# A change to a kernel

A Trainium2 kernel in raw Bass. Each change is traced through the code before it is run; then its result is given, and at the end why.

## The inputs

The reference program's inputs, by name, type and shape:

~~~text
r_dense_features: float32 [512, 128]
ids: int32 [512, 26]
tbl_0: float32 [1250, 128]
tbl_1: float32 [12500, 128]
tbl_2: float32 [12500, 128]
tbl_3: float32 [1250, 128]
tbl_4: float32 [1250, 128]
tbl_5: float32 [125000, 128]
tbl_6: float32 [12500, 128]
tbl_7: float32 [12500, 128]
tbl_8: float32 [1000, 128]
tbl_9: float32 [12500, 128]
tbl_10: float32 [1250, 128]
tbl_11: float32 [1000, 128]
tbl_12: float32 [1250, 128]
tbl_13: float32 [1250, 128]
tbl_14: float32 [1000, 128]
tbl_15: float32 [1000, 128]
tbl_16: float32 [1000, 128]
tbl_17: float32 [12500, 128]
tbl_18: float32 [1250, 128]
tbl_19: float32 [12500, 128]
tbl_20: float32 [12500, 128]
tbl_21: float32 [1000, 128]
tbl_22: float32 [1000, 128]
tbl_23: float32 [1000, 128]
tbl_24: float32 [1250, 128]
tbl_25: float32 [1000, 128]
W_top1: float32 [607, 512]
b_top1: float32 [512]
W_top2: float32 [512, 256]
b_top2: float32 [256]
W_top3: float32 [256, 1]
~~~

## The kernel

This version passes the check below.

~~~python
from contextlib import ExitStack
import numpy as np
import concourse.bass as bass
from concourse import mybir
P = 128
TABLES = 26
SLOTS = TABLES + 1
SIDE = SLOTS - 1
QUAD = 32
PER_BANK = 4
PARTS = 3
ONE_HOT = [23, 22, 21, 16, 15, 14]
LOOKUP_P = 125
LOOKUP_CHUNKS = 8
BUFFERS = 3
TILE_GROUPS = [(0, 4), (4, 8), (8, 12), (12, 15), (18, 22), (25, 27)]
HALF_GROUPS = [(1, 9), (9, 15), (18, 22), (25, 27)]
GATHERED = [slot for group in HALF_GROUPS for slot in range(*group)]
assert sorted([0] + GATHERED + [f + 1 for f in ONE_HOT]) == list(range(SLOTS))
KEPT = [(0, 4, 4), (4, 8, 8), (8, 12, 12), (12, 16, 16), (16, 20, 20),
        (20, 22, 22), (22, 24, 24), (24, 25, 26), (25, 26, 26)]
KEPT_BY_VECTOR = 5
KEPT_SPLIT = KEPT[KEPT_BY_VECTOR][0]
KEPT_AT = np.cumsum([0] + [(stop - start) * width for start, stop, width in KEPT]).tolist()
PAIR_BLOCKS = KEPT_AT[-1] // P
assert KEPT_AT[-1] == PAIR_BLOCKS * P
F32 = mybir.dt.float32
BF16 = mybir.dt.bfloat16
F16 = mybir.dt.float16
I32 = mybir.dt.int32
ALU = mybir.AluOpType
ACT = mybir.ActivationFunctionType
class Span:
    def __init__(self, tile, half=None):
        self.tile, self.half = tile, half
        self.partitions = slice(0, P) if half is None else slice(half * P // 2, (half + 1) * P // 2)
        self.size = self.partitions.stop - self.partitions.start
        self.samples = slice(tile * P + self.partitions.start, tile * P + self.partitions.stop)
        self.quads = range(self.partitions.start // QUAD, self.partitions.stop // QUAD)
        groups = TILE_GROUPS if half is None else HALF_GROUPS
        self.groups = [(0, 1)] * (half == 0) + groups
def spans_of(batch):
    tiles = batch // P
    return [Span(t) for t in range(tiles - 1)] + [Span(tiles - 1, half) for half in (0, 1)]
WHOLE_LOOKUPS = len(ONE_HOT) - 2
ORDER = """
    busy 50, lookup 0, lookup 1, lookup 2, lookup 3,
    turn 0.0, turn 0.1, lookup 4, turn 0.2, turn 0.3, lookup 5, turn 0.4, turn 0.5, late 4.0, late 4.1,
    gram 0, turn 1.0, turn 1.1, late 4.2, pairs 0, dense 0, layer1 0, turn 1.2, layer2 0,
    turn 1.3, turn 1.4, turn 1.5, layer3 0, late 5.0,
    gram 1, turn 2.0, turn 2.1, late 5.1, pairs 1, dense 1, layer1 1, turn 2.2, layer2 1,
    turn 2.3, turn 2.4, turn 2.5, layer3 1, late 5.2,
    gram 2, turn 3.0, turn 3.1, turn 3.2, pairs 2, dense 2, layer1 2, turn 3.3, layer2 2, turn 3.4, busy 10,
    layer3 2, busy 10,
    gram 3, turn 4.0, turn 4.1, pairs 3, busy 10, turn 4.2, dense 3, busy 8, turn 4.3, busy 6,
    gram 4, busy 30, pairs 4, busy 8, layer1 3, busy 6, layer2 3, layer3 3
"""
def steps_in(order):
    for step in order.split(","):
        what, which = step.split()
        first, _, second = which.partition(".")
        yield what, int(first), int(second or 0)
def gathers_of(spans):
    for u, span in enumerate(spans):
        step = 1 if span.half is None else 2
        for place in range(0, len(GATHERED), step):
            yield u, GATHERED[place:place + step]
def dlrm_tower(nc, dense, ids_and_bases, ids_by_table, constants, tables, lookup_bases, w_pairs, w_dense,
               b1, w2, b2, w3, y):
    batch = dense.shape[0]
    hidden1, hidden2 = w_pairs.shape[2], w2.shape[2]
    TILES = batch // P
    UNITS1 = hidden1 // P
    UNITS2 = hidden2 // P
    H1_HALF = UNITS1 // 2
    SPANS = spans_of(batch)
    STEPS = list(steps_in(ORDER))
    GATHERS = list(gathers_of(SPANS))
    LATE_SAMPLES = slice(batch // 2, batch)
    EARLY_SAMPLES = [slice(0, batch if i < WHOLE_LOOKUPS else LATE_SAMPLES.start) for i in range(len(ONE_HOT))]
    SPANS_TO = [sum(span.tile <= t for span in SPANS) for t in range(TILES)]
    TURN = {(u, g): i for i, (u, g) in enumerate((u, g) for what, u, g in STEPS if what == "turn")}
    with ExitStack() as ctx:
        def sb(name, shape, dt=F32):
            return ctx.enter_context(nc.sbuf_tensor(name, shape, dt))
        def psum(name, shape):
            return ctx.enter_context(nc.psum_tensor(name, shape, F32))
        def sem(name):
            return ctx.enter_context(nc.semaphore(name))
        ids_sb = sb("ids_sb", [P, 2, len(GATHERS)], I32)
        row_at = sb("row_at", [P, len(GATHERS)], I32)
        dense_sb = sb("dense_sb", [P, TILES, P])
        rows = sb("rows", [P, len(GATHERS), P])
        constants_sb = sb("constants_sb", [P, P + LOOKUP_CHUNKS])
        eye = constants_sb[:, 0:P]
        row_numbers = constants_sb[:, P:P + LOOKUP_CHUNKS]
        features = sb("features", [P, batch, SLOTS])
        ids_spread = sb("ids_spread", [P, len(ONE_HOT), batch], I32)
        ids_half = sb("ids_half", [P, 2, batch], F16)
        table_sb = sb("table_sb", [P, 2, LOOKUP_CHUNKS * P])
        table_parts = sb("table_parts", [P, BUFFERS, PARTS, LOOKUP_CHUNKS * P], BF16)
        table_rest = sb("table_rest", [P, LOOKUP_CHUNKS * P])
        chosen = sb("chosen", [P, BUFFERS, LOOKUP_CHUNKS, batch], BF16)
        zeros = sb("zeros", [P, P], BF16)
        products = sb("products", [P, SIDE, QUAD])
        kept = sb("kept", [P, 2, PAIR_BLOCKS * P])
        pairs = sb("pairs", [P, 2, PAIR_BLOCKS, P])
        w_pairs_sb = sb("w_pairs_sb", [P, PAIR_BLOCKS, hidden1])
        w_dense_sb = sb("w_dense_sb", [P, 2, hidden1])
        w_dense_sum = sb("w_dense_sum", [P, hidden1])
        b1_sb = sb("b1_sb", [P, UNITS1])
        w2_sb = sb("w2_sb", [P, UNITS1, hidden2])
        b2_sb = sb("b2_sb", [P, UNITS2])
        w3_sb = sb("w3_sb", [P, UNITS2])
        h1 = sb("h1", [P, UNITS1, P])
        h2 = sb("h2", [P, UNITS2, P])
        y_sb = sb("y_sb", [P, TILES])
        turned_ps = [psum(f"turned_ps{i}", [P, PER_BANK * P]) for i in range(2)]
        gram_ps = psum("gram_ps", [P, 2, QUAD * QUAD // 2])
        gram = gram_ps[:, :, :].rearrange("p b (s m) -> p (b s) m", m=QUAD)
        lookup_ps = [gram_ps[:, i, :] for i in range(2)]
        pairs_ps = psum("pairs_ps", [P, PAIR_BLOCKS, P])
        h1_ps = [psum(f"h1_ps{i}", [P, UNITS1 // 2, P]) for i in range(2)]
        h2_ps = h1_ps[0][:, 0:UNITS2, :]
        y_ps = h1_ps[1][:, 0, 0:1]
        late_bank = psum("late_bank", [P, PER_BANK * P])
        late_ps = late_bank[:, 0:batch - LATE_SAMPLES.start]
        idle_ps = late_bank[:, PER_BANK * P - P:PER_BANK * P]
        ids_in = sem("ids_in")
        constants_in = sem("constants_in")
        dense_in = sem("dense_in")
        w1_in = sem("w1_in")
        w_rest_in = sem("w_rest_in")
        ids_spread_in = [sem(f"ids_spread_in{i}") for i in range(len(ONE_HOT))]
        table_in = [sem(f"table_in{i}") for i in range(2)]
        gathered = [[sem(f"gathered_{u}_{g}") for g in range(len(span.groups))] for u, span in enumerate(SPANS)]
        row_at_done = sem("row_at_done")
        zeros_set = sem("zeros_set")
        ids_halved = sem("ids_halved")
        chosen_done = sem("chosen_done")
        hi_done = sem("hi_done")
        rest_done = sem("rest_done")
        mid_done = sem("mid_done")
        lo_done = sem("lo_done")
        looked_up = sem("looked_up")
        lookup_copied = sem("lookup_copied")
        looked_up_late = sem("looked_up_late")
        late_copied = sem("late_copied")
        w_dense_summed = sem("w_dense_summed")
        turned = sem("turned")
        features_act = sem("features_act")
        features_dve = sem("features_dve")
        gram_done = sem("gram_done")
        products_done = sem("products_done")
        kept_dve = sem("kept_dve")
        kept_act = sem("kept_act")
        pairs_turned = sem("pairs_turned")
        pairs_copied = sem("pairs_copied")
        h1_done = sem("h1_done")
        h1_relu_act = sem("h1_relu_act")
        h1_relu_dve = sem("h1_relu_dve")
        h2_done = sem("h2_done")
        h2_relu = sem("h2_relu")
        y_done = sem("y_done")
        y_copied = sem("y_copied")
        y_out = sem("y_out")
        def load_table(queue, i):
            first = lookup_bases[i]
            by_partition = tables[first:first + LOOKUP_P * LOOKUP_CHUNKS, :].rearrange("(p c) d -> p (c d)", p=LOOKUP_P)
            for lo, hi in ((0, 112), (112, LOOKUP_P)):
                queue.dma_start(table_sb[lo:hi, i % 2, :], by_partition[lo:hi, :]).then_inc(table_in[i % 2], 16)
        def load_ids_spread(queue, i):
            queue.dma_start(ids_spread[:, i, :],
                            ids_by_table[i:i + 1, :].to_broadcast([P, batch])).then_inc(ids_spread_in[i], 16)
        def rows_of(u, slots):
            return len(slots) * SPANS[u].size
        def group_of(u, slot):
            return next(g for g, (first, stop) in enumerate(SPANS[u].groups) if first <= slot < stop)
        def blocks(u, g):
            first, stop = SPANS[u].groups[g]
            dense_block = [dense_sb[:, SPANS[u].tile, :]] if first == 0 else []
            return dense_block + [rows[0:rows_of(v, slots), i, :] for i, (v, slots) in enumerate(GATHERS)
                                  if v == u and first <= slots[0] < stop]
        def copy_of_turned(u, g):
            first, stop = SPANS[u].groups[g]
            if SPANS[u].half == 0 and first == 0:
                samples = slice(SPANS[u].tile * P, (SPANS[u].tile + 1) * P)
            else:
                samples = SPANS[u].samples
            size = samples.stop - samples.start
            here = turned_ps[TURN[u, g] % 2][:, 0:(stop - first) * size]
            return (features[:, samples, first:stop].rearrange("d s f -> d f s"),
                    here.rearrange("d (f s) -> d f s", s=size))
        def kept_run(u, run):
            start, stop, width = KEPT[run]
            out = kept[SPANS[u].partitions, u % 2, KEPT_AT[run]:KEPT_AT[run + 1]]
            return out.rearrange("s (m n) -> s m n", n=width), products[SPANS[u].partitions, start:stop, 0:width]
        def copies(count, parity):
            return (count + 1 - parity) // 2
        block = ctx.enter_context(nc.Block())
        @block.sync
        def _(sp):
            sp.dma_start(ids_sb[:, :, :], ids_and_bases).then_inc(ids_in, 16)
            load_ids_spread(sp, 0)
            sp.dma_start(constants_sb[:, :], constants).then_inc(constants_in, 16)
            load_table(sp, 1)
            load_ids_spread(sp, 1)
            sp.dma_start(dense_sb[:, :, :], dense.rearrange("(t p) d -> p t d", p=P)).then_inc(dense_in, 16)
            for i in range(2, len(ONE_HOT)):
                load_ids_spread(sp, i)
                sp.wait_ge(rest_done, i - 1)
                load_table(sp, i)
            sp.dma_start(w_dense_sb[:, :, :], w_dense).then_inc(w1_in, 16)
            sp.dma_start(w_pairs_sb[:, :, :], w_pairs).then_inc(w1_in, 16)
            sp.dma_start(b1_sb[:, :], b1).then_inc(w_rest_in, 16)
            sp.dma_start(w2_sb[:, :, :], w2).then_inc(w_rest_in, 16)
            sp.dma_start(b2_sb[:, :], b2).then_inc(w_rest_in, 16)
            sp.dma_start(w3_sb[:, :], w3).then_inc(w_rest_in, 16)
            sp.wait_ge(y_copied, TILES)
            sp.dma_start(y, y_sb[:, :]).then_inc(y_out, 16)
            sp.wait_ge(y_out, 16)
        @block.gpsimd
        def _(pool):
            pool.wait_ge(row_at_done, 1)
            for i, (u, slots) in enumerate(GATHERS):
                n = rows_of(u, slots)
                pool.indirect_dma_start(
                    out=rows[0:n, i, :], out_offset=None, in_=tables,
                    in_offset=bass.IndirectOffsetOnAxis(ap=row_at[0:n, i:i + 1], axis=0),
                ).then_inc(gathered[u][group_of(u, slots[0])], 16)
        @block.tensor
        def _(pe):
            def lookup_part(out, i, part, samples, as_chosen=False):
                for c in range(LOOKUP_CHUNKS):
                    if as_chosen:
                        pe.wait_ge(chosen_done, i * LOOKUP_CHUNKS + c + 1)
                    last = nc.tensor.matmul(
                        out, table_parts[0:LOOKUP_P, i % BUFFERS, part, c * P:(c + 1) * P],
                        chosen[0:LOOKUP_P, i % BUFFERS, c, samples],
                        start=part == 0 and c == 0, stop=part == PARTS - 1 and c == LOOKUP_CHUNKS - 1)
                return last
            def lookup(i):
                if i >= 2:
                    pe.wait_ge(lookup_copied, i - 1)
                samples = EARLY_SAMPLES[i]
                for part, ready in enumerate((hi_done, mid_done, lo_done)):
                    pe.wait_ge(ready, i + 1)
                    last = lookup_part(lookup_ps[i % 2][:, samples], i, part, samples, as_chosen=part == 0)
                last.then_inc(looked_up, 1)
            def late_lookup(i, part):
                if i > WHOLE_LOOKUPS and part == 0:
                    pe.wait_ge(late_copied, i - WHOLE_LOOKUPS)
                last = lookup_part(late_ps, i, part, LATE_SAMPLES)
                if part == PARTS - 1:
                    last.then_inc(looked_up_late, 1)
            def turn(u, g):
                i = TURN[u, g]
                if i == 0:
                    pe.wait_ge(constants_in, 16)
                    pe.wait_ge(dense_in, 16)
                gathers = sum(v == u and group_of(u, slots[0]) == g for v, slots in GATHERS)
                if gathers:
                    pe.wait_ge(gathered[u][g], 16 * gathers)
                if i >= 2:
                    pe.wait_ge((features_act, features_dve)[i % 2], copies(i, i % 2))
                for k, block_in in enumerate(blocks(u, g)):
                    n = block_in.shape[0]
                    last = nc.tensor.transpose(turned_ps[i % 2][:, k * P:k * P + n], block_in, eye[0:n, 0:n])
                last.then_inc(turned, 1)
            def gram_of(u):
                span = SPANS[u]
                groups = 1 + max(TURN[u, g] for g in range(len(span.groups)))
                pe.wait_ge(features_act, copies(groups, 0))
                pe.wait_ge(features_dve, copies(groups, 1))
                if u == 0:
                    pe.wait_ge(lookup_copied, len(ONE_HOT))
                if LATE_SAMPLES.start == span.samples.start:
                    pe.wait_ge(late_copied, len(ONE_HOT) - WHOLE_LOOKUPS)
                if u >= 1:
                    pe.wait_ge(products_done, 2 * (u - (span.half == 1)))
                for j in range(QUAD):
                    for q in span.quads:
                        sample = span.tile * P + q * QUAD + j
                        last = nc.tensor.matmul(
                            gram[q * QUAD:q * QUAD + SIDE, j, 0:SIDE],
                            features[:, sample, 0:SIDE], features[:, sample, 1:SLOTS],
                            start=True, stop=True)
                last.then_inc(gram_done, 1)
            def turn_pairs(u):
                own = SPANS[u].partitions
                if u >= 1:
                    pe.wait_ge(pairs_copied, u)
                pe.wait_ge(kept_act, u + 1)
                pe.wait_ge(kept_dve, u + 1)
                for k in range(PAIR_BLOCKS):
                    last = nc.tensor.transpose(pairs_ps[:, k, own], kept[own, u % 2, k * P:(k + 1) * P], eye[own, own])
                last.then_inc(pairs_turned, 1)
            def layer1_dense(t):
                if t == 0:
                    pe.wait_ge(w1_in, 32)
                    pe.wait_ge(w_dense_summed, 1)
                else:
                    pe.wait_ge(h2_relu, t)
                    pe.wait_ge(y_copied, t)
                for c in range(UNITS1):
                    nc.tensor.matmul(h1_ps[c // H1_HALF][:, c % H1_HALF, :], w_dense_sum[:, c * P:(c + 1) * P],
                                     features[:, t * P:(t + 1) * P, 0], start=c % H1_HALF == 0, stop=False,
                                     skip_group_check=True)
            def layer1(t):
                pe.wait_ge(pairs_copied, SPANS_TO[t])
                for c in range(UNITS1):
                    for k in range(PAIR_BLOCKS):
                        last = nc.tensor.matmul(h1_ps[c // H1_HALF][:, c % H1_HALF, :],
                                                w_pairs_sb[:, k, c * P:(c + 1) * P], pairs[:, t % 2, k, :],
                                                start=False, stop=k == PAIR_BLOCKS - 1, skip_group_check=True)
                    if c % H1_HALF == H1_HALF - 1:
                        last.then_inc(h1_done, 1)
            def layer2(t):
                if t == 0:
                    pe.wait_ge(w_rest_in, 64)
                for half, ready in enumerate((h1_relu_act, h1_relu_dve)):
                    pe.wait_ge(ready, t + 1)
                    for c in range(UNITS2):
                        for k in range(half * H1_HALF, (half + 1) * H1_HALF):
                            last = nc.tensor.matmul(h2_ps[:, c, :], w2_sb[:, k, c * P:(c + 1) * P],
                                                    h1[:, k, :], start=c == 0 and k == 0,
                                                    stop=k == UNITS1 - 1, skip_group_check=True)
                last.then_inc(h2_done, 1)
            def layer3(t):
                pe.wait_ge(h2_relu, t + 1)
                for k in range(UNITS2):
                    last = nc.tensor.matmul(y_ps, h2[:, k, :], w3_sb[:, k:k + 1],
                                            start=k == 0, stop=k == UNITS2 - 1)
                last.then_inc(y_done, 1)
            def stay_busy(products):
                pe.wait_ge(zeros_set, 1)
                for _ in range(products):
                    nc.tensor.matmul(idle_ps, zeros[:, :], zeros[:, :], start=True, stop=True)
            for what, t, g in STEPS:
                if what == "lookup":
                    lookup(t)
                elif what == "late":
                    late_lookup(t, g)
                elif what == "dense":
                    layer1_dense(t)
                elif what == "busy":
                    stay_busy(t)
                elif what == "turn":
                    turn(t, g)
                elif what == "gram":
                    gram_of(t)
                elif what == "pairs":
                    turn_pairs(t)
                elif what == "layer1":
                    layer1(t)
                elif what == "layer2":
                    layer2(t)
                else:
                    layer3(t)
        @block.scalar
        def _(act):
            load_table(act, 0)
            def prepare(i):
                b = i % BUFFERS
                act.wait_ge(ids_spread_in[i], 16)
                if i >= 2:
                    act.wait_ge(chosen_done, (i - 1) * LOOKUP_CHUNKS)
                nc.scalar.activation(ids_half[0:LOOKUP_P, i % 2, :], ids_spread[0:LOOKUP_P, i, :],
                                     ACT.Copy).then_inc(ids_halved, 1)
                act.wait_ge(table_in[i % 2], 32 * (i // 2 + 1))
                if i >= BUFFERS:
                    act.wait_ge(looked_up, i - BUFFERS + 1)
                nc.scalar.activation(table_parts[0:LOOKUP_P, b, 0, :], table_sb[0:LOOKUP_P, i % 2, :],
                                     ACT.Copy).then_inc(hi_done, 1)
                act.wait_ge(rest_done, i + 1)
                nc.scalar.activation(table_parts[0:LOOKUP_P, b, 1, :], table_rest[0:LOOKUP_P, :],
                                     ACT.Copy).then_inc(mid_done, 1)
            prepare(0)
            prepare(1)
            for what, t, g in STEPS:
                if what == "lookup":
                    if t + 2 < len(ONE_HOT):
                        prepare(t + 2)
                    act.wait_ge(looked_up, t + 1)
                    samples = EARLY_SAMPLES[t]
                    nc.scalar.activation(features[:, samples, ONE_HOT[t] + 1], lookup_ps[t % 2][:, samples],
                                         ACT.Copy).then_inc(lookup_copied, 1)
                elif what == "late" and g == PARTS - 1:
                    act.wait_ge(looked_up_late, t - WHOLE_LOOKUPS + 1)
                    nc.scalar.activation(features[:, LATE_SAMPLES, ONE_HOT[t] + 1], late_ps,
                                         ACT.Copy).then_inc(late_copied, 1)
                elif what == "turn" and TURN[t, g] % 2 == 0:
                    act.wait_ge(turned, TURN[t, g] + 1)
                    out, here = copy_of_turned(t, g)
                    nc.scalar.activation(out, here, ACT.Copy).then_inc(features_act, 1)
                elif what == "gram":
                    act.wait_ge(products_done, 2 * t + 1)
                    if t >= 2:
                        act.wait_ge(pairs_turned, t - 1)
                    for run in range(KEPT_BY_VECTOR, len(KEPT)):
                        out, part = kept_run(t, run)
                        last = nc.scalar.activation(out, part, ACT.Copy)
                    last.then_inc(kept_act, 1)
                elif what == "pairs":
                    own, tile = SPANS[t].partitions, SPANS[t].tile
                    act.wait_ge(pairs_turned, t + 1)
                    if tile >= 2:
                        act.wait_ge(h1_done, 2 * (tile - 1))
                    nc.scalar.activation(pairs[:, tile % 2, :, own], pairs_ps[:, :, own],
                                         ACT.Copy).then_inc(pairs_copied, 1)
                elif what == "layer1":
                    if t == 0:
                        act.wait_ge(w_rest_in, 64)
                    else:
                        act.wait_ge(h2_done, t)
                    act.wait_ge(h1_done, 2 * t + 1)
                    for c in range(H1_HALF):
                        last = nc.scalar.activation(h1[:, c, :], h1_ps[0][:, c, :], ACT.Relu, bias=b1_sb[:, c:c + 1])
                    last.then_inc(h1_relu_act, 1)
                elif what == "layer2":
                    if t >= 1:
                        act.wait_ge(y_done, t)
                    act.wait_ge(h2_done, t + 1)
                    for c in range(UNITS2):
                        last = nc.scalar.activation(h2[:, c, :], h2_ps[:, c, :], ACT.Relu, bias=b2_sb[:, c:c + 1])
                    last.then_inc(h2_relu, 1)
                elif what == "layer3":
                    act.wait_ge(y_done, t + 1)
                    nc.scalar.activation(y_sb[:, t:t + 1], y_ps, ACT.Copy).then_inc(y_copied, 1)
        @block.vector
        def _(dve):
            def choose(i, chunks):
                dve.wait_ge(ids_halved, i + 1)
                if i == 0:
                    dve.wait_ge(constants_in, 16)
                if i >= BUFFERS:
                    dve.wait_ge(looked_up, i - BUFFERS + 1)
                for c in chunks:
                    nc.vector.tensor_scalar(chosen[0:LOOKUP_P, i % BUFFERS, c, :], ids_half[0:LOOKUP_P, i % 2, :],
                                            row_numbers[0:LOOKUP_P, c:c + 1], None,
                                            ALU.is_equal).then_inc(chosen_done, 1)
            def leave_rest(i):
                dve.wait_ge(hi_done, i + 1)
                if i >= 1:
                    dve.wait_ge(lo_done, i)
                nc.vector.tensor_tensor(table_rest[0:LOOKUP_P, :], table_sb[0:LOOKUP_P, i % 2, :],
                                        table_parts[0:LOOKUP_P, i % BUFFERS, 0, :], ALU.subtract).then_inc(rest_done, 1)
            def prepare(i):
                early = LOOKUP_CHUNKS // 2 if i == 0 else 0
                if early:
                    choose(i, range(early))
                leave_rest(i)
                choose(i, range(early, LOOKUP_CHUNKS))
                dve.wait_ge(mid_done, i + 1)
                nc.vector.tensor_tensor(table_parts[0:LOOKUP_P, i % BUFFERS, 2, :], table_rest[0:LOOKUP_P, :],
                                        table_parts[0:LOOKUP_P, i % BUFFERS, 1, :], ALU.subtract).then_inc(lo_done, 1)
            nc.vector.memset(zeros[:, :], 0.0).then_inc(zeros_set, 1)
            dve.wait_ge(ids_in, 16)
            nc.vector.tensor_tensor(row_at[:, :], ids_sb[:, 0, :], ids_sb[:, 1, :], ALU.add).then_inc(row_at_done, 1)
            prepare(0)
            prepare(1)
            for what, t, g in STEPS:
                if what == "lookup":
                    if t + 2 < len(ONE_HOT):
                        prepare(t + 2)
                    elif t + 2 == len(ONE_HOT):
                        dve.wait_ge(w1_in, 32)
                        nc.vector.tensor_tensor(w_dense_sum[:, :], w_dense_sb[:, 0, :], w_dense_sb[:, 1, :],
                                                ALU.add).then_inc(w_dense_summed, 1)
                elif what == "turn" and TURN[t, g] % 2 == 1:
                    dve.wait_ge(turned, TURN[t, g] + 1)
                    out, here = copy_of_turned(t, g)
                    nc.vector.tensor_copy(out, here).then_inc(features_dve, 1)
                elif what == "gram":
                    dve.wait_ge(gram_done, t + 1)
                    if t >= 1:
                        dve.wait_ge(kept_act, t)
                        dve.wait_ge(kept_dve, t)
                    own = SPANS[t].partitions
                    for cols in (slice(KEPT_SPLIT, SIDE), slice(0, KEPT_SPLIT)):
                        nc.vector.transpose(products[own, cols, :],
                                            gram[own, :, cols].rearrange("p s m -> p m s")).then_inc(products_done, 1)
                    dve.wait_ge(products_done, 2 * t + 2)
                    if t >= 2:
                        dve.wait_ge(pairs_turned, t - 1)
                    for run in range(KEPT_BY_VECTOR):
                        out, part = kept_run(t, run)
                        last = nc.vector.tensor_copy(out, part)
                    last.then_inc(kept_dve, 1)
                elif what == "layer1":
                    if t == 0:
                        dve.wait_ge(w_rest_in, 64)
                    else:
                        dve.wait_ge(h2_done, t)
                    dve.wait_ge(h1_done, 2 * t + 2)
                    for c in range(H1_HALF, UNITS1):
                        last = nc.vector.tensor_scalar(h1[:, c, :], h1_ps[1][:, c - H1_HALF, :],
                                                       b1_sb[:, c:c + 1], 0.0, ALU.add, ALU.max)
                    last.then_inc(h1_relu_dve, 1)
def pairs_weights(w_top1, first_pair):
    out = np.zeros((PAIR_BLOCKS * P, w_top1.shape[1]), w_top1.dtype)
    at = 0
    for start, stop, width in KEPT:
        for m in range(start, stop):
            for n in range(width):
                if n <= m:
                    out[at] = w_top1[first_pair + n * SLOTS - n * (n + 1) // 2 + m - n]
                at += 1
    return out.reshape(PAIR_BLOCKS, P, -1).transpose(1, 0, 2)
def kernel(**inputs):
    import concourse.bacc as bacc
    from concourse.bass_utils import run_bass_kernel_spmd
    a = {name: np.asarray(value) for name, value in inputs.items()}
    batch, dim = a["r_dense_features"].shape
    w1 = a["W_top1"]
    n_pairs = SLOTS * (SLOTS - 1) // 2
    def units_on_partitions(w):
        return w.reshape(w.shape[0] // P, P, -1).transpose(1, 0, 2)
    spans = spans_of(batch)
    bases = np.cumsum([0] + [a[f"tbl_{f}"].shape[0] for f in range(TABLES)])
    gathers = list(gathers_of(spans))
    ids_and_bases = np.zeros((P, 2, len(gathers)), np.int32)
    for i, (u, slots) in enumerate(gathers):
        for k, slot in enumerate(slots):
            here = slice(k * spans[u].size, (k + 1) * spans[u].size)
            ids_and_bases[here, 0, i] = a["ids"][spans[u].samples, slot - 1]
            ids_and_bases[here, 1, i] = bases[slot - 1]
    laid = {
        "dense": a["r_dense_features"],
        "ids_and_bases": ids_and_bases,
        "ids_by_table": a["ids"][:, ONE_HOT].T,
        "constants": np.concatenate([np.eye(P), np.arange(P * LOOKUP_CHUNKS).reshape(P, LOOKUP_CHUNKS)],
                                    axis=1).astype(np.float32),
        "tables": np.concatenate([a[f"tbl_{f}"] for f in range(TABLES)]),
        "w_pairs": pairs_weights(w1, dim),
        "w_dense": np.stack([w1[:dim], w1[dim + n_pairs:]], axis=1),
        "b1": a["b_top1"].reshape(-1, P).T,
        "w2": units_on_partitions(a["W_top2"]),
        "b2": a["b_top2"].reshape(-1, P).T,
        "w3": units_on_partitions(a["W_top3"])[:, :, 0],
    }
    laid = {name: np.ascontiguousarray(value) for name, value in laid.items()}
    nc = bacc.Bacc("TRN2", target_bir_lowering=False, num_devices=1)
    d = {name: nc.dram_tensor(name, v.shape, mybir.dt.from_np(v.dtype), kind="ExternalInput").ap()
         for name, v in laid.items()}
    y = nc.dram_tensor("y", [P, batch // P], F32, kind="ExternalOutput").ap()
    assert all(a[f"tbl_{f}"].shape[0] == LOOKUP_P * LOOKUP_CHUNKS for f in ONE_HOT)
    dlrm_tower(nc, d["dense"], d["ids_and_bases"], d["ids_by_table"], d["constants"],
               d["tables"], [int(bases[f]) for f in ONE_HOT],
               d["w_pairs"], d["w_dense"], d["b1"], d["w2"], d["b2"], d["w3"], y)
    result = run_bass_kernel_spmd(nc, [laid], core_ids=[0])
    return result.results[0]["y"].T.reshape(batch, 1)
~~~

## The check

Each version is built for the chip and then run in the instruction-level simulator with its race detector on. The run must end, and the outputs must be finite and agree with the reference within bounds. A version can fail by a data race, a semaphore race, a deadlock, NaN or inf, wrong values, a read of memory that it has not written, or a refusal by the build. The simulator fills memory that was never written with NaN and refuses most reads of bytes that still belong to an earlier tile. The race detector takes semaphore waits and drains, with what follows from them, as order. Queue order serves between TensorE's matmuls and transposes, except in the row-tile case below; on another engine it does not order a compute instruction's write after an earlier compute instruction's read, whatever the distance. It also counts as data races, when nothing orders them, two engines on one PSUM bank and 32-partition quadrant, reads included; two matmuls from different row tiles of one tiling mode into one bank and quadrant; and two Pool instructions in which different Q7 cores both read or both write the same 16 partitions, the cores being counted from each operand's start partition. A wait on an engine's compute instruction covers its earlier compute instructions. Most reads of SBUF or PSUM bytes last written under another tensor's name are refused, padding included.

## Change 1, to the kernel above

~~~diff
--- before.py
+++ after.py
@@ -47,13 +47,13 @@
     busy 50, lookup 0, lookup 1, lookup 2, lookup 3,
     turn 0.0, turn 0.1, lookup 4, turn 0.2, turn 0.3, lookup 5, turn 0.4, turn 0.5, late 4.0, late 4.1,
     gram 0, turn 1.0, turn 1.1, late 4.2, pairs 0, dense 0, layer1 0, turn 1.2, layer2 0,
-    turn 1.3, turn 1.4, turn 1.5, layer3 0, late 5.0,
+    turn 1.3, turn 1.4, layer3 0, turn 1.5, late 5.0,
     gram 1, turn 2.0, turn 2.1, late 5.1, pairs 1, dense 1, layer1 1, turn 2.2, layer2 1,
-    turn 2.3, turn 2.4, turn 2.5, layer3 1, late 5.2,
-    gram 2, turn 3.0, turn 3.1, turn 3.2, pairs 2, dense 2, layer1 2, turn 3.3, layer2 2, turn 3.4, busy 10,
-    layer3 2, busy 10,
-    gram 3, turn 4.0, turn 4.1, pairs 3, busy 10, turn 4.2, dense 3, busy 8, turn 4.3, busy 6,
-    gram 4, busy 30, pairs 4, busy 8, layer1 3, busy 6, layer2 3, layer3 3
+    turn 2.3, turn 2.4, late 5.2, layer3 1, turn 2.5, busy 5,
+    gram 2, turn 3.0, turn 3.1, dense 2, pairs 2, layer1 2, turn 3.2, layer2 2, turn 3.3, busy 8,
+    layer3 2, turn 3.4, busy 5,
+    gram 3, turn 4.0, dense 3, busy 20, pairs 3, turn 4.1, busy 30, turn 4.2, busy 8, turn 4.3, busy 6,
+    gram 4, busy 36, pairs 4, busy 10, layer1 3, busy 6, layer2 3, busy 16, layer3 3
 """
 def steps_in(order):
     for step in order.split(","):
~~~

### Trace

1. The one hunk edits only `ORDER`, which drives the PE, ACT and DVE loops alike.
- Line 4: `layer3 0` moves before `turn 1.5` (`y_ps`, `turned_ps`).
- Line 6: `late 5.2` before `layer3 1`, `turn 2.5` after it, `busy 5` added (`late_bank`).
- Lines 7-8: `dense 2` before `pairs 2`; `turn 3.2`, `3.3`, `3.4` move later (`h1_ps`, `pairs_ps`).
- Line 9: `dense 3` before `pairs 3`; `turn 4.1` after it; busy steps added.
- Line 10: busy counts change, `busy 16` added before `layer3 3`.

2. Shapes. `layer3` runs 0..3, so TILES = 4, batch = 512. Spans 0-2 are whole tiles, spans 3 and 4 the halves of tile 3. `LATE_SAMPLES` = 256:512. Turns keep their relative order, so `TURN` is unchanged: 0-5, 6-11, 12-17, 18-22 (span 3, five groups), 23-26 (span 4). Each `gram u` still follows all turns of span u, so its `features_act`/`features_dve` counts are reachable.

3. Busy steps. `idle_ps = late_bank[:, 384:512]` shares its bank with `late_ps = late_bank[:, 0:256]`. Can a busy matmul meet the ScalarE copy of `late_ps`? The new `busy 5` follows `late 5.2, layer3 1, turn 2.5` and precedes `gram 2`, whose `pe.wait_ge(late_copied, 2)` comes too late to help. The check counts two engines on one bank and quadrant as a race, disjoint columns or not.

4. What PE knows before `busy 5`. ACT's order here: copy for turn 2.4 (index 16, even), `late 5.2` copy (`late_copied` → 2), `layer3 1` copy (`y_copied` → 2). Turn 2.5 has index 17, odd, so DVE copies it.
- `layer3(1)` waits `h2_relu >= 2`, raised by ACT at `layer2 1`, before the late copy in ACT's stream.
- `turn(2,5)` waits `(features_act, features_dve)[1] >= copies(17,1) = (17+1-1)//2 = 8`: DVE copies of indices 1..15. Index 15 is turn 2.3; the DVE copy waited only `turned >= 16`, a PE event before `late 5.2`.
- It also waits `gathered[2][5]`, a Pool DMA semaphore tied only to `row_at_done`.
- `stay_busy` waits `zeros_set >= 1` only.
No wait covers ACT's `late 5.2` copy.

5. The other direction: is ACT's read ordered after the busy matmuls? It waits `looked_up_late >= 2`, raised on the last matmul of `late 5.2`, which precedes them. So `nc.scalar.activation(features[:, LATE_SAMPLES, ...], late_ps, ACT.Copy)` reads `late_bank` on all 128 partitions while five `nc.tensor.matmul(idle_ps, zeros, zeros)` write the same bank on all four quadrants, unordered both ways. The Trainium skill page "PSUM — Partial Sum Buffer" states that a TensorE write and a ScalarE read collide on one bank and quadrant even at disjoint columns. In the original order no busy step lay between `late 4.0` and `gram 2`; the later ones were all behind the `late_copied >= 2` wait in `gram_of(2)`. This is a new bank conflict.

6. Does anything fail earlier? `layer3 0` before `turn 1.5`: `layer3(0)` waits `h2_relu >= 1`, raised at `layer2 0`. It writes `y_ps` in `h1_ps[1]`, last read by DVE in `layer1 0`, covered by the `h1_relu_dve >= 1` wait in `layer2(0)`. Turn 1.5 (index 11) waits `features_dve >= 5`, index 9, already issued. `late 5.0` waits `late_copied >= 1`, raised at `late 4.2`. All close.

7. The accumulation group 5.0-5.2 in `late_bank` has no busy step inside it, so no `start=True` clears its bits midway; `busy 5` follows the group's end and leaves columns 0:256 untouched. Values survive.

8. `dense 2` before `pairs 2`: waits `h2_relu >= 2` and `y_copied >= 2`, both from steps earlier in the order. It reads `features[:, 256:384, 0]`, written by turn 2.0's copy, covered by `gram 2`'s waits. `pairs 2` writes `pairs_ps`, another tensor, so the `h1_ps` bits stay set for `layer1 2`.

9. `dense 3` after `turn 4.0`: waits `h2_relu >= 3`, `y_copied >= 3`; `layer3 2` precedes it, so no cycle forms. It reads `features[:, 384:512, 0]`, all 128 samples written by turn 3.0 (`half == 0 and first == 0`, index 18), covered by `gram 3`'s wait `features_act >= copies(23,0) = 12`. Closed.

10. Later busy steps all follow `gram 2`'s `late_copied >= 2` wait, including `busy 16`. ACT's `pairs 3` wait `h1_done >= 4` needs only `layer1 1`. No deadlock appears.

11. Weighing. Steps 6-10 close. The one fault is step 5: `busy 5` writing `idle_ps` against ScalarE's read of `late_ps` in the same bank, with no semaphore path either way. The detector judges by waits, so it should report this on any schedule. The forecast is a data race, a PSUM bank conflict on `late_bank`.

Verdict before the run: it fails with a data race (chance of passing: 6 in 100).

### Result

The version failed with a data race.

~~~text
PsumBankConflict: PSUM bank conflict (core 0): Activation READ(late_bank) and the earlier PE WRITE(late_bank) both use PSUM bank 7, partitions 0-31, and nothing orders them: the earlier instruction is PE instruction #624 and engine Activation is only synchronized with PE instructions through #615.
Prior Instruction I-1085 :  PE Matmult out=[dt.float32@late_bank_set+384:[[512, 128], [1, 128]]] in=[dt.bfloat16@zeros_set:[[128, 128], [1, 128]], dt.bfloat16@zeros_set:[[128, 128], [1, 128]]] start_tensor_calc=True stop_tensor_calc=True tile_size=(128, 128) tile_position=(0, 0) 
Current Instruction I-1738 : ACT Activation wait:S[looked_up_late]>=2 out=[dt.float32@features_set+6927:[[13824, 128], [27, 256]]] in=[dt.float32@late_bank_set:[[512, 128], [1, 256]], 0, 1, 0] func=ActivationFunctionType.Copy  update:S[late_copied]++1
~~~

## Trying a fix

Step 5 of the trace found this fault. PE instruction #624 is a matmul of `busy 5` writing `late_bank` at +384; the Activation waiting for `looked_up_late` >= 2 is the `late 5.2` copy, synchronized with PE only through #615. `stay_busy` must wait on `late_copied`.

~~~diff
--- before.py
+++ after.py
@@ -333,8 +333,11 @@
                                             start=k == 0, stop=k == UNITS2 - 1)
                 last.then_inc(y_done, 1)
-            def stay_busy(products):
+            def stay_busy(products, lates):
                 pe.wait_ge(zeros_set, 1)
+                if lates:
+                    pe.wait_ge(late_copied, lates)
                 for _ in range(products):
                     nc.tensor.matmul(idle_ps, zeros[:, :], zeros[:, :], start=True, stop=True)
+            lates = 0
             for what, t, g in STEPS:
                 if what == "lookup":
@@ -342,8 +345,9 @@
                 elif what == "late":
                     late_lookup(t, g)
+                    lates += g == PARTS - 1
                 elif what == "dense":
                     layer1_dense(t)
                 elif what == "busy":
-                    stay_busy(t)
+                    stay_busy(t, lates)
                 elif what == "turn":
                     turn(t, g)
~~~

`lates` is 0 at `busy 50` and 2 from `busy 5` on, so each later busy step follows both copies of `late_ps`. The new wait risks a cycle, but ScalarE reaches the second copy needing only PE steps up to `late 5.2`, so it ends. The new order is kept whole. The remaining risk is a second fault hidden behind the first; the moved `dense` and `turn` steps recount as covered. Chance of passing: 93 in 100.

The patched version passed the check.

The run confirms that ordering the filler matmuls after ScalarE's copies clears the reported conflict, and that the rest of the new order holds in the simulator; the patched version was not run on a chip. The patch cures the fault and keeps every line of the new `ORDER`. It gives up the overlap of `busy 5` with the second late copy. Moving `busy 5` behind the `late_copied` wait in `gram 2` is another place to mend.

## Why change 1 failed

The rule, stated in the check: two engines on one PSUM bank and 32-partition quadrant need an order, disjoint columns and reads included. In the kernel before the change, every busy step after the late lookups came behind `pe.wait_ge(late_copied, len(ONE_HOT) - WHOLE_LOOKUPS)` in `gram 2`.

The Trainium skill, page "PSUM — Partial Sum Buffer", states that a TensorE write overlapping a ScalarE read in one bank and quadrant raises `PSUM_COLLISION` and mostly gives the reader wrong data, so a run on a chip would be harmed whenever the two overlap in time (not run).

The trace in hindsight. The forecast was right. Steps 3 to 5 decided it, and they hold: step 3 found the shared bank, step 4 showed that no TensorE wait before `busy 5` covers the `late 5.2` copy (`copies(17,1)` = 8 recounts), and step 5 named the pair that collides. The patched version adds only the wait in `stay_busy` and its count, and keeps the new `ORDER`. Its pass agrees in the simulator with the closures of steps 6 to 10; the trace named no second fault.

To carry over. When a step order is rearranged and filler matmuls write a spare slice of a PSUM bank that another engine evacuates, check at each filler position that waits order the filler matmuls and the evacuation, in either direction, directly or through other semaphores. Compare by bank and quadrant, not by columns.
